# A change to a kernel

A Trainium2 kernel in raw Bass. Each change is traced through the code before it is run; then its result is given, and at the end why.

## The inputs

From the reference program:

~~~python
kernel_name = 'mk_gnn_resnorm_d4_gnn_r64_590b6a'
~~~

The reference program's inputs, by name, type and shape:

~~~text
x: float32 [50000, 256]
src: int32 [25000]
dst: int32 [25000]
edge_type_16: int32 [25000]
edge_type_24: int32 [25000]
edge_weight: float32 [25000]
L0_gnn_W: float32 [256, 512]
L0_gnn_gamma: float32 [256]
L0_gnn_beta: float32 [256]
L1_gnn_W1: float32 [16, 64, 4, 4]
L1_gnn_root1: float32 [256, 256]
L1_gnn_bias1: float32 [256]
L1_gnn_W2: float32 [16, 64, 4, 4]
L1_gnn_root2: float32 [256, 256]
L1_gnn_bias2: float32 [256]
L2_gnn_relation_emb: float32 [24, 256]
L2_gnn_fc_w: float32 [256, 512]
L2_gnn_fc_b: float32 [256]
L3_gnn_W1: float32 [256, 256]
L3_gnn_b1: float32 [256]
L3_gnn_W2: float32 [256, 256]
L3_gnn_b2: float32 [256]
~~~

## The kernel

This version passes the check below. Parts that the changes do not touch are left out, as marked.

~~~python
from contextlib import ExitStack
import math
import numpy as np
import concourse.bass as bass
from concourse import mybir
F32 = mybir.dt.float32
BF16 = mybir.dt.bfloat16
F16 = mybir.dt.float16
I32 = mybir.dt.int32
ALU = mybir.AluOpType
ACT = mybir.ActivationFunctionType
AX = mybir.AxisListType
P = 128
N_NODES, D, N_EDGES = 50000, 256, 25000
# ... lines 15 to 17 left out
HOP, OCT = 16, 8
ALL_ROWS = ROWS + HOP * P
# ... lines 20 to 23 left out
MAX_ITEMS = MAIN + 2 * (N_EDGES // (P + 1))
ITEM_CHUNKS = -(-(MAX_ITEMS + 3 * RING) // P)
ITEMS = ITEM_CHUNKS * P
R1, R2 = 16, 24
ROW = D + 2 * R2
# ... lines 29 to 40 left out
HOPS_FIXED = -(-TILES // HOP) - 1
OCTETS_FIXED = HOPS_FIXED * 2
LATER = -(-MAX_ITEMS // RING) * RING + 3 * RING - OCTETS_FIXED * OCT
LANDINGS = 3
# ... lines 45 to 50 left out
LOAD, STORE, LAST = range(3)
# ... lines 52 to 66 left out
        self.kind = sb("rel_kind", [1, CHUNKS], I32)
# ... lines 68 to 70 left out
        self.places = sb("places", [EP, 2, EC], I32)
class Phase:
# ... lines 73 to 83 left out
    def sb(self, name, shape, dt):
        return self.ctx.enter_context(self.nc.sbuf_tensor(f"{self.name}_{name}", shape, dt))
    def ps(self, name, shape, dt=F32):
        return self.ctx.enter_context(self.nc.psum_tensor(f"{self.name}_ps_{name}", shape, dt))
    def __exit__(self, *error):
        if error[0] is None:
# ... lines 90 to 92 left out
            for first, end in zip(firsts, ends):
                self.nc.gpsimd.sem_clear(range(first, end))
# ... lines 95 to 97 left out
    def __init__(self, sb, name, size=CHUNK_SLOTS * D):
        self.rows = sb(f"landing_{name}", [P, size], F32)
    def slots(self, count, width=D):
# ... lines 101 to 105 left out
def move_tiles(sp, graph, s, tiles, source, result, target, later=(), lead=0):
    streams = [(tiles, source, s["in_x"], s[s["x_done"]], lead)] + list(later)
# ... lines 108 to 117 left out
    rows = rows_of("store", LOAD, 0)
# ... lines 119 to 124 left out
    for stream in streams:
        for ahead in range(0, stream[4], RING):
            rows = rows_of("store", LOAD, ahead + RING)
            for k in range(min(RING, stream[4] - ahead)):
                load(stream, rows[k], k, ahead + k + 1)
    with sp.Fori(0, groups) as g:
        rows = rows_of("store", STORE, g * RING)
        next_rows = {n: rows_of(n, LOAD, (g + 1) * RING + n) for n in leads}
        for k in range(RING):
# ... lines 134 to 139 left out
            sp.dma_start(target[bass.ds(rows[k], P), :], result[:, k, :]).then_inc(s["stored"][k], 16)
# ... lines 141 to 149 left out
def gather_rows(pool, graph, s, index, gathered, source, extra=0, field=OTHER, count=N_NODES, between=None, wide=False, clear=False):
# ... lines 151 to 161 left out
        both = slice(slot, slot + 2)
# ... lines 163 to 190 left out
def ring_sems(ph, x_done, g_done="g_done", residual=False):
    s = {k: ph.sem(k) for k in ("zeroed", "out_ready", "passed", "index_copied")}
    s["in_x"] = [ph.sem(f"in_x{k}") for k in range(RING)]
    s["in_g"] = [ph.pool_dma_sem(f"in_g{k}") for k in range(PAIRS)]
    s["stored"] = [ph.sem(f"stored{k}") for k in range(RING)]
    if residual:
        s["in_res"] = [ph.sem(f"in_res{k}") for k in range(RING)]
# ... lines 198 to 200 left out
class Chain:
    def __init__(self, eng, sem):
        self.eng, self.sem, self.count = eng, sem, 0
    def step(self, instruction):
        self.count += 1
        instruction.then_inc(self.sem, 1)
        self.eng.wait_ge(self.sem, self.count)
# ... lines 208 to 237 left out
        self.before = sb("before", [P, P], BF16)
        self.not_before = sb("not_before", [P, P], BF16)
def make_constants(nc, c):
    with Phase(nc, "const") as ph:
        made, numbered, spared = ph.sem("made"), ph.sem("numbered"), ph.sem("spared")
        with nc.Block() as block:
# ... lines 244 to 250 left out
            def _(pool):
# ... lines 252 to 266 left out
                chain.step(pool.affine_select(out=c.before[:], in_=c.before[:], compare_op=ALU.is_ge, fill=1.0,
                                              base=0, pattern=[[-1, P]], channel_multiplier=1))
                chain.step(pool.affine_select(out=c.not_before[:], in_=c.not_before[:], compare_op=ALU.is_ge,
                                              fill=0.0, base=0, pattern=[[-1, P]], channel_multiplier=1))
class Tables:
# ... lines 272 to 276 left out
        self.base, self.end, self.tmp, self.tmp2, self.main, self.tile = (
            ph.sb(k, [P, ITEM_CHUNKS], F32) for k in ("base", "end", "tmp", "tmp2", "main", "tile"))
        self.junk = junk
        self.gi = ph.sb("gi", [P, 2], I32)
    def make(self, dve, c, graphs, chain):
# ... lines 282 to 286 left out
        for o in range(2):
# ... lines 288 to 294 left out
            mixed = slice(whole, whole + 1)
# ... lines 296 to 342 left out
def sort_edges(nc, c, arrays, graphs, relations, edges, item_records, item_rows, w, parts, a):
    src, dst, kind16, kind24, weight = arrays
    BATCH, WIDTH, JUNKS = 7, TILES + 1, 4
# ... lines 346 to 348 left out
    with Phase(nc, "sort") as ph:
# ... lines 350 to 370 left out
        def part_of(t, first, *shape):
            size = math.prod(shape)
            assert first + size <= RELATIONS * EC
            return t[:, first:first + size].rearrange("p (a b) -> p a b", b=shape[-1])
# ... lines 375 to 398 left out
        s_tab, s_rows, s_table = ph.sem("tab"), ph.sem("rows"), ph.sem("table")
# ... lines 400 to 403 left out
        with nc.Block() as block:
            @block.sync
            def _(sp):
# ... lines 407 to 412 left out
                loads = load_weights(nc, sp, s_weights, w, parts, a)
# ... lines 414 to 416 left out
                sp.wait_ge(s_weights, loads * 16)
            @block.vector
            def _(dve):
# ... lines 420 to 472 left out
                def find_rank(column):
                    for o in range(2):
# ... lines 475 to 477 left out
                        width = WIDTH + column
# ... lines 479 to 505 left out
                    chain.step(dve.scalar_tensor_tensor(b["count"][:], b["seed"][:], 2.0, b["seed"][:], ALU.is_ge, ALU.mult))
                    chain.step(dve.tensor_tensor_scan(b["end"][:], c.ones_row[:], b["count"][:], float(MAIN), ALU.mult, ALU.add))
                    chain.step(dve.tensor_tensor(b["base"][:], b["end"][:], b["count"][:], ALU.subtract))
# ... lines 509 to 587 left out
            def _(pool):
# ... lines 589 to 594 left out
                by_dst = Scatter(pool, s_dst, item_records[1][:], edges.places[:, 1, :], lambda column: rec[1][:, column, :])
# ... lines 596 to 616 left out
    def __init__(self, group, n, general=None):
        self.number = group * PAIRS + n
# ... lines 619 to 621 left out
        self.both = slice(self.slot, self.slot + 2)
        self.bank = self.slot // 2 % 2
        self.general = general if general is not None else isinstance(self.number, int) and self.number >= PAIRS_FIXED
# ... lines 625 to 643 left out
        for step, ahead in steps:
# ... lines 645 to 655 left out
        for step, ahead in steps:
# ... lines 657 to 663 left out
        for step, ahead in steps:
# ... lines 665 to 672 left out
        for step, ahead in steps:
# ... lines 674 to 680 left out
    def __init__(self, ph, name, eps, slots=RING):
# ... lines 682 to 717 left out
def mean_layer(nc, c, graph, w, gamma, beta, eps, x_in, x_both, x_out, edges, records, landing, unused):
    PAIRS_UNROLLED = TILES // RING * PAIRS
    with Phase(nc, "l0") as ph:
# ... lines 721 to 724 left out
        both = ph.sb("both", [P, HOP, 2 * D], F32)
# ... lines 726 to 728 left out
        ps_a = [ph.ps(f"a{k}", [P, 2 * D])[:, 0:D] for k in range(2)]
# ... lines 730 to 733 left out
        in_both = s["in_x"] + [ph.sem(f"in_x{k}") for k in range(RING, HOP)]
        s_records = [ph.pool_dma_sem(f"records{k}") for k in range(2)]
        inner, outer = Norm(ph, "inner", eps), Norm(ph, "outer", eps)
        with nc.Block() as block:
            @block.sync
            def _(sp):
# ... lines 740 to 745 left out
                for half in range(2):
                    rows = rows_of(load_regs, LOAD, half * RING)
# ... lines 748 to 752 left out
                with sp.Fori(0, hops) as g:
                    for half in range(2):
                        first = g * HOP + half * RING
                        rows = rows_of(store_regs, STORE, first)
                        next_rows = rows_of(load_regs, LOAD, first + HOP)
                        for k in range(RING):
                            sp.wait_ge(s["summed"], first + (k + 1))
                            load(next_rows[k], half * RING + k)
                            sp.wait_ge(s["out_ready"], first + (k + 1))
                            sp.dma_start(x_out[bass.ds(rows[k], P), :], result[:, k, :]).then_inc(s["stored"][k], 16)
# ... lines 763 to 769 left out
            def _(pool):
                by_dst = Scatter(pool, s_records, records[:], edges.places[:, 1, :], lambda column: edges.records[:, column, :])
# ... lines 772 to 778 left out
            def _(dve):
# ... lines 780 to 813 left out
                dve.memset(landing.slots(CHUNK_SLOTS)[:, RING:, :], 0.0).then_inc(s["rest_cleared"], 1)
# ... lines 815 to 852 left out
def count_edges_and_message(nc, c, graphs, all_node_rows, relations, records, name, blocks, x_in, messages, landing):
# ... lines 854 to 861 left out
    graph, node_rows = graphs[1], all_node_rows[1]
    assert FAST % P == 0 and FIRST_LOOK + 2 * FAST_GROUPS <= PAIRS_ALL
    with Phase(nc, name) as ph:
        R = CHUNK_RING
# ... lines 866 to 872 left out
        kind = ph.sb("kind", [P, RING, R1], BF16)
# ... lines 874 to 877 left out
        hot_t = ph.sb("hot_t", [P, 2, RING, P], F32)
        kind2 = ph.sb("kind2", [P, 2, RING, R1], F32)
        own = ph.sb("own", [P, 2, RING, R1], F32)
# ... lines 881 to 892 left out
        with nc.Block() as block:
            @block.sync
            def _(sp):
                rows = messages.rearrange("(c p) d -> p c d", p=P)
                def store(pair):
                    n = pair % (R // 2)
                    sp.wait_ge(s["message"], pair + 3)
                    sp.dma_start(rows[:, 2 * pair:2 * pair + 2, :], message[:, 2 * n:2 * n + 2, :]).then_inc(s_stored[n], 16)
# ... lines 901 to 920 left out
                with sp.Fori(FAST_GROUPS // 2, (groups + 1) // 2) as both:
                    for h in range(2):
                        first = sp.snap((both + 1) * 2 * RING + h * RING, min_val=0, max_val=ITEMS - RING)
                        sp.wait_ge(s["hot_t"], both * 2 + (h + 1))
# ... lines 925 to 950 left out
            def _(dve):
# ... lines 952 to 954 left out
                def make(item, half):
# ... lines 956 to 958 left out
                    kinds(kind[:, quad, :], item, HALF).then_inc(s["made"], 1)
# ... lines 960 to 965 left out
                def compare(g, odd):
                    if not odd:
                        dve.wait_ge(key_in[g % 2], (g // 2 + 1) * 16)
                    for k in range(odd * HALF, (odd + 1) * HALF):
# ... lines 970 to 972 left out
                        dve.tensor_scalar(same[:, j % 2, :], key_row[:, g % 2, k, :], key[:, j:j + 1], 0.0, ALU.is_equal, ALU.add,
                                          accum_out=graph.share[:, j:j + 1]).then_inc(s["compared"], 1)
                def look(j, h, lap):
                    dve.wait_ge(row_in[h], (lap - (FAST_GROUPS // 2 - 1)) * 16)
                    dve.sem_inc(s["passed"], 1)
                    dve.tensor_scalar(hot_t[:, h], row[:, h], c.item_id[:, 0:1], None, ALU.is_equal).then_inc(s["hot_t"], 1)
                    kinds(kind2[:, h], j, RING).then_inc(s["kind2"], 1)
                def take(j, g, h):
                    dve.wait_ge(s["looked"], g + 1)
                    dve.tensor_tensor(own[:, h], kind2[:, h], ps_e[h].rearrange("p (k r) -> p k r", r=R1), ALU.mult)\
                        .then_inc(s["own"], 1)
                    pass_wait(dve, s, s["own"], g + 1)
                    dve.tensor_reduce(graph.share[:, bass.ds(j, RING)], own[:, h], AX.X, ALU.add).then_inc(s["shared"], 1)
# ... lines 986 to 993 left out
                dve.memset(graph.share[:], 1.0).then_inc(s["chain"], 1)
# ... lines 995 to 1026 left out
                dve.tensor_scalar(graph.share[:], graph.share[:], 1.0, None, ALU.max).then_inc(s["chain"], 1)
# ... lines 1028 to 1049 left out
            def _(pe):
# ... lines 1051 to 1072 left out
                def count(g):
# ... lines 1074 to 1081 left out
                def look_up(g, h):
                    pe.load(last_regs, graph.table[0:1, LAST, bass.ds(g * RING, RING)])
                    pass_wait(pe, s, s["hot_t"], g + 1)
# ... lines 1085 to 1090 left out
                for q in range(2 * ITEM_CHUNKS):
# ... lines 1092 to 1096 left out
                    else:
                        first = q % ITEM_CHUNKS * P
# ... lines 1099 to 1102 left out
                pe.sem_inc(s["counted"], 2 * FAST_GROUPS)
# ... lines 1104 to 1121 left out
def message_phase(nc, c, relations, name, blocks, x_in, messages, landing):
    with Phase(nc, name) as ph:
        R = CHUNK_RING
# ... lines 1125 to 1136 left out
        with nc.Block() as block:
            @block.sync
            def _(sp):
                sp.dma_start(wide[:], blocks).then_inc(s_wide, 16)
                rows = messages.rearrange("(c p) d -> p c d", p=P)
# ... lines 1142 to 1220 left out
def relation_layer(nc, c, graph, name, root, bias, eps, x_in, messages, x_out, landing, residual=None, project=None):
    with Phase(nc, name) as ph:
# ... lines 1223 to 1237 left out
        s = ring_sems(ph, "turned", "b_done", residual is not None)
# ... lines 1239 to 1243 left out
        with nc.Block() as block:
            @block.sync
            def _(sp):
                later = () if residual is None else ((res, residual, s["in_res"], s["res_done"], 4 + 2 * r),)
# ... lines 1248 to 1252 left out
            def _(dve):
# ... lines 1254 to 1266 left out
                def add_bias(pair):
# ... lines 1268 to 1275 left out
                    else:
                        for j, k in pair.each():
                            pass_wait(dve, s, s["in_res"][k], (pair.lap + 1) * 16)
# ... lines 1279 to 1308 left out
            def _(act):
                def evacuate(pair):
# ... lines 1311 to 1314 left out
                    for j, k in pair.each():
                        act.activation(x_t[:, k, :], ps_x[pair.bank][:, k % 2, :], ACT.Copy,
                                       scale=graph.first[:, bass.ds(j, 1)]).then_inc(s["xt"], 1)
# ... lines 1318 to 1336 left out
            def _(pe):
                def turn(pair):
                    if not isinstance(pair.number, int) or pair.number > 1:
                        pe.wait_ge(s["xt"], pair.item - 2)
                    for j, k in pair.each():
                        pe.wait_ge(s["in_x"][k], (pair.lap + 1) * 16)
# ... lines 1343 to 1377 left out
def interaction_layer(nc, c, graph, w1, w2, bias, eps, x_in, x_out, landing):
    with Phase(nc, "l3") as ph:
# ... lines 1380 to 1389 left out
        ps_a, ps_x, ps_b = ([ph.ps(f"{n}{k}", [P, 2, D]) for k in range(2)] for n in "axb")
        both_bias = bias[:].unsqueeze(1).broadcast_to([P, 2, D])
        s = ring_sems(ph, "turned", "a_done", residual=True)
# ... lines 1393 to 1396 left out
        with nc.Block() as block:
            @block.sync
            def _(sp):
                move_tiles(sp, graph, s, x, x_in, result, x_out, ((res, x_in, s["in_res"], s["summed"], 2),), lead=8)
# ... lines 1401 to 1404 left out
            def _(dve):
# ... lines 1406 to 1440 left out
                def add(pair):
                    pair.wait(dve, s["inverted"])
                    for j, k in pair.each():
                        pass_wait(dve, s, s["in_res"][k], (pair.lap + 1) * 16)
# ... lines 1445 to 1470 left out
            def _(pe):
                def later(pair, n):
# ... lines 1473 to 1483 left out
                def turn(pair):
                    if later(pair, 2):
                        pe.wait_ge(s["xt"], pair.number - 1)
                    for j, k in pair.each():
                        pe.wait_ge(s["in_x"][k], (pair.lap + 1) * 16)
# ... lines 1489 to 1508 left out
class InverseRoot:
    def __init__(self, ph, name):
        self.v, self.log, self.y, self.a, self.b, self.root = (
            ph.sb(f"{name}_{k}", [P, HOP], F32) for k in ("v", "log", "y", "a", "b", "root"))
        self.have_v, self.logged, self.first, self.s_a, self.s_b, self.done = (
            ph.sem(f"{name}_{k}") for k in ("have_v", "logged", "first", "s_a", "s_b", "done"))
    def guess(self, act, shift, pair):
# ... lines 1516 to 1518 left out
        act.activation(self.y[:, pair.both], self.log[:, pair.both], ACT.Exp, scale=-0.5, bias=shift[:])\
            .then_inc(self.first, 1)
    def square(self, dve, pair):
        pair.wait(dve, self.first)
# ... lines 1523 to 1532 left out
class Octet:
    def __init__(self, group, n, general=None):
        self.number = group * 2 + n
        self.item = group * HOP + OCT * n
        self.base = OCT * (n % 2)
        self.half = n % 2
        self.lap = group + n // 2
        self.both = slice(self.base, self.base + OCT)
        self.dynamic = not isinstance(self.number, int)
        self.landing = self.half
        self.landings = self.lap + (1 - HOPS_FIXED + OCTETS_FIXED // LANDINGS)
        self.general = general if self.dynamic else self.number >= OCTETS_FIXED
        assert self.general is not None
        if not self.general and not self.dynamic:
            self.landing, self.landings = self.number % LANDINGS, self.number // LANDINGS + 1
        self.landed_at = slice(self.landing * OCT, (self.landing + 1) * OCT)
    def landed(self, loads):
        if self.general:
            return loads[1][self.half], (self.lap + (1 - HOPS_FIXED)) * (16 * OCT)
        return loads[0][self.half], (self.lap + 1) * 16
    def each(self):
        return [(self.item + q, self.base + q) for q in range(OCT)]
    def after(self, n):
        return self.dynamic or self.number >= n
    def wait(self, eng, sem):
        eng.wait_ge(sem, self.number + 1)
    def wait_items(self, eng, sem):
        eng.wait_ge(sem, self.item + OCT)
def load_hops(eng, graph):
    return (load_groups(eng, graph) + 1) // 2
def run_octets(eng, graph, steps):
    hops = load_hops(eng, graph)
    for n in range(-max(ahead for _, ahead in steps), 0):
        for step, ahead in steps:
            if n + ahead >= 0:
                step(Octet(0, n + ahead))
    for n in range(OCTETS_FIXED):
        for step, ahead in steps:
            step(Octet(0, n + ahead))
    with eng.Fori(HOPS_FIXED, hops) as g:
        for n in range(2):
            for step, ahead in steps:
# ... lines 1575 to 1602 stand in the diff
        ps_a = ps_s[:, 0:OCT * R2].rearrange("p (k r) -> p k r", r=R2)
        half_row = ROW // 2
        if last_hop:
            ps_g, ps_spare = ph.ps("g", [P, OCT, D]), ph.ps("spare", [P, 2 * D])[:, 0:TILES + 1]
# ... lines 1607 to 1612 stand in the diff
            if last_hop:
                return ps_g[:, q, :]
            if q == 7:
                return ps_s[:, OCT * R2:OCT * R2 + ROW]
            if q in (2, 5):
                return ps_g[:, q - q // 3 - 2:q - q // 3, ROW:ROW + half_row]
            return ps_g[:, q - q // 3, 0:ROW]
        def split(q):
            return not last_hop and q in (2, 5)
        def like_sums(q, rows):
            return rows.rearrange("p (a b) -> p a b", a=2) if split(q) else rows
        def parts_of(q):
            if not split(q):
                return [(sums(q), slice(0, width))]
            return [(sums(q)[:, a, :], slice(a * half_row, (a + 1) * half_row)) for a in range(2)]
        s = {k: ph.sem(k) for k in (
            "zeroed", "g_zeroed", "passed", "index_copied", "out_ready", "hot", "kind", "masked", "looked", "both", "own", "plain",
            "score", "e_done", "peak", "top", "wrapped", "old_top", "minus", "below", "empty", "shrunk", "chance", "p_turned", "made",
            "agg_done", "mixed", "added", "guarded", "squared", "summed",
            "scaled")}
        s["stored"] = [ph.sem(f"stored{k}") for k in range(HOP)]
        in_row = [ph.sem(f"in_row{k}") for k in range(2)]
        in_x, in_head, in_res = ([[ph.sem(f"{n}_{kind}{k}") for k in range(2)] for kind in ("fixed", "later")]
                                 for n in ("in_x", "in_head", "in_res"))
        in_g = [ph.pool_dma_sem(f"in_g{k}") for k in range(2 * LANDINGS)]
        inv = InverseRoot(ph, "inv")
        if last_hop:
            norm, inv2 = Norm(ph, "norm", None, HOP), InverseRoot(ph, "inv2")
        with nc.Block() as block:
            @block.sync
            def _(sp):
# ... lines 1644 to 1647 left out
                def load_names(octet):
                    if octet.after(2):
# ... lines 1650 to 1652 left out
                        sp.sem_inc(s["passed"], 1)
                    sp.dma_start(row[:, octet.both, :], node_rows[bass.ds(octet.item, OCT), :].partition_broadcast(P))\
                        .then_inc(in_row[octet.half], 16)
                def load_tiles(octet, target, source, columns, loads):
                    if octet.general:
                        rows = rows_of("load", LOAD, octet)
                        for q in range(OCT):
                            sp.dma_start(target[:, q, :], source[bass.ds(rows[q], P), columns]).then_inc(loads[1][octet.half], 16)
                    else:
# ... lines 1662 to 1672 stand in the diff
                    load_tiles(octet, head[:, octet.both, :], x_in, slice(D + R2, ROW), in_head)
                def load_res(octet):
                    if octet.after(1):
                        sp.wait_ge(s["summed"], octet.item)
                        sp.sem_inc(s["passed"], 1)
                    load_tiles(octet, res[:], residual, slice(0, D), in_res)
                def store(octet):
                    rows = rows_of("store", STORE, octet)
                    for q in range(OCT):
                        k = octet.base + q
                        if last_hop and q < SCALED_BY_DVE:
                            sp.wait_ge(s["scaled"], octet.number * SCALED_BY_DVE + (q + 1))
                        elif last_hop:
# ... lines 1686 to 1688 left out
                        sp.dma_start(x_out[bass.ds(rows[q], P), :], result[:, k, :]).then_inc(s["stored"][k], 16)
                hops = load_hops(sp, graph)
                for k in range(HOP):
                    sp.sem_inc(s["stored"][k], 16)
                for n in range(2):
                    load_names(Octet(0, n))
                    load_heads(Octet(0, n))
                    load_x(Octet(0, n))
                if last_hop:
                    load_res(Octet(0, 0))
                for n in (2, 3):
                    load_names(Octet(0, n))
                    load_heads(Octet(0, n))
                load_x(Octet(0, 2))
                load_names(Octet(0, 4))
                load_heads(Octet(0, 4))
                def serve(next_octet):
                    if last_hop:
                        load_res(next_octet(1))
                    load_x(next_octet(3))
                    load_names(next_octet(5))
                    load_heads(next_octet(5))
                    store(next_octet(0))
                LOOPED = (OCTETS_FIXED - 5) // 2
                with sp.Fori(0, LOOPED) as g:
                    for n in range(2):
                        serve(lambda ahead: Octet(g, n + ahead, general=False))
                for n in range(2 * LOOPED, OCTETS_FIXED):
                    serve(lambda ahead: Octet(0, n + ahead))
                with sp.Fori(HOPS_FIXED, hops) as g:
                    for n in range(2):
                        serve(lambda ahead: Octet(g, n + ahead, general=True))
                for k in range(HOP):
                    sp.wait_ge(s["stored"][k], (hops + 1) * 16)
# ... lines 1723 to 1729 stand in the diff
                    sp.wait_ge(in_row[h], (hops + (3 - h)) * 16)
                    sp.sem_inc(s["passed"], 1)
            @block.gpsimd
            def _(pool):
                limit = pool.alloc_register(f"limit_{name}")
                pool.reg_mov(limit, N_NODES - 1)
                if not last_hop:
                    for n in range(LANDINGS):
                        pool.memset(gathered[:, n * OCT:(n + 1) * OCT, :], 0.0).then_inc(s["g_zeroed"], 1)
                    pool.wait_ge(s["g_zeroed"], LANDINGS)
                def gather_by(octet, q, rows):
                    k = octet.landing * OCT + q
                    pool.indirect_dma_start(gathered[:, k, :], None, x_in[0:N_NODES, :], bass.IndirectOffsetOnAxis(ap=rows, axis=0),
                                            bounds_check=limit, oob_is_err=False).then_inc(in_g[k // 4], 16)
                def wait_free(octet, h):
                    places = 2 if octet.general else LANDINGS
                    if octet.after(places):
                        pool.wait_ge(s["agg_done"], octet.item + (h * 4 + 4 - places * OCT))
                        pool.sem_inc(s["passed"], 1)
                def gather(octet):
                    for h in range(2):
                        quad = slice(h * 4, h * 4 + 4)
# ... lines 1752 to 1771 left out
                with pool.Fori(fixed, hops) as g:
                    for h in range(2):
                        last = Octet(g + (2 - h), h, general=True)
                        for quad in range(2):
                            pool.wait_ge(in_g[last.landing * 2 + quad], last.landings * 64)
                            pool.sem_inc(s["passed"], 1)
                pool.wait_ge(in_g[2 * LANDINGS - 2], OCTETS_FIXED // LANDINGS * 64)
                pool.wait_ge(in_g[2 * LANDINGS - 1], OCTETS_FIXED // LANDINGS * 64)
            @block.vector
            def _(dve):
# ... lines 1782 to 1793 left out
                def find_kinds(o):
                    dve.tensor_tensor(kind[:, o.both, :],
                                      graph.meta[:, bass.ds(o.item, OCT), KIND].unsqueeze(2).broadcast_to([P, OCT, R2]),
                                      c.iota[:, 0:R2].unsqueeze(1).broadcast_to([P, OCT, R2]), ALU.is_equal)\
                        .then_inc(s["kind"], 1)
                def scores(o):
                    for h in range(2):
                        pass_wait(dve, s, in_g[o.landing * 2 + h], o.landings * 64)
                    o.wait(dve, s["looked"])
                    dve.tensor_tensor(both[:], ps_a, gathered[:, o.landed_at, D:D + R2], ALU.add).then_inc(s["both"], 1)
                    pass_wait(dve, s, s["kind"], o.number + 1)
                    o.wait(dve, s["both"])
                    dve.tensor_tensor(own[:], both[:], kind[:, o.both, :], ALU.mult).then_inc(s["own"], 1)
                    o.wait(dve, s["own"])
                    dve.tensor_reduce(plain[:], own[:], AX.X, ALU.add).then_inc(s["plain"], 1)
# ... lines 1809 to 1811 left out
                def guard(o):
                    pass_wait(dve, s, s["chance"], o.item + OCT)
                    if o.general:
                        o.wait(dve, s["empty"])
                        dve.tensor_tensor(guarded[:, o.half, :], share[:, o.both], empty[:, o.half, :], ALU.add)\
                            .then_inc(s["guarded"], 1)
                    else:
                        dve.scalar_tensor_tensor(guarded[:, o.half, :], peak[:, o.both], FLOOR, share[:, o.both], ALU.is_le, ALU.add)\
                            .then_inc(s["guarded"], 1)
                def add_self(o, h):
                    first, end = halves[h]
                    if h == 0:
                        pass_wait(dve, s, s["guarded"], o.number + 1)
                        pass_wait(dve, s, *o.landed(in_x))
                    if not last_hop and o.after(2):
                        pass_wait(dve, s, s["out_ready"], o.item + (end + 1 - HOP))
# ... lines 1828 to 1834 stand in the diff
                        return
                    first, end = halves[h]
                    if h == 0:
                        pass_wait(dve, s, s["shrunk"], o.number + 1)
                    pass_wait(dve, s, s["mixed"], o.item + end)
                    for j, k in o.each()[first:end]:
                        q = k % OCT
                        dve.wait_ge(s["added"], j + 1)
                        dve.scalar_tensor_tensor(z[:, k, :], z[:, (k - 1) % HOP, :], shrink[:, o.half, q:q + 1], z[:, k, :],
                                                 ALU.mult, ALU.add).then_inc(s["added"], 1)
                def maximum(o):
                    o.wait(dve, s["e_done"])
                    dve.tensor_reduce(peak[:, o.both], ps_e[:], AX.X, ALU.max).then_inc(s["peak"], 1)
                    if not o.general:
# ... lines 1849 to 1852 left out
                    if o.after(1):
                        pass_wait(dve, s, s["wrapped"] if o.half == 0 else s["top"], o.lap if o.half == 0 else o.number)
                    o.wait(dve, s["peak"])
                    dve.tensor_tensor_scan(top[:, o.base + 1:o.base + 1 + OCT], restart[:, bass.ds(o.item - OCTETS_FIXED * OCT, OCT)], peak[:, o.both],
                                           top[:, o.base:o.base + 1], ALU.add, ALU.max).then_inc(s["top"], 1)
                    o.wait(dve, s["top"])
                    dve.tensor_tensor(old_top[:], top[:, o.both], restart[:, bass.ds(o.item - OCTETS_FIXED * OCT, OCT)], ALU.add)\
                        .then_inc(s["old_top"], 1)
                    dve.tensor_scalar(below[:, o.half, :], top[:, o.base + 1:o.base + 1 + OCT], -1.0, -FLOOR, ALU.mult, ALU.min)\
                        .then_inc(s["below"], 1)
                    dve.tensor_scalar(empty[:, o.half, :], top[:, o.base + 1:o.base + 1 + OCT], FLOOR, None, ALU.is_le)\
# ... lines 1864 to 1867 left out
                    if o.half == 1:
                        dve.tensor_copy(top[:, 0:1], top[:, HOP:HOP + 1]).then_inc(s["wrapped"], 1)
# ... lines 1870 to 1872 left out
                def add_residual(o):
                    pass_wait(dve, s, inv.done, o.number + 1)
                    pass_wait(dve, s, *o.landed(in_res))
# ... lines 1876 to 1898 left out
                dve.tensor_scalar(restart[:], graph.keep[:, OCTETS_FIXED * OCT:OCTETS_FIXED * OCT + LATER], -2 * MASK, 2 * MASK, ALU.mult, ALU.add).then_inc(s["zeroed"], 1)
                dve.wait_ge(s["zeroed"], 2)
                dve.sem_inc(s["added"], OCTETS_FIXED * OCT + 1)
                for n in ("top", "old_top", "empty", "minus"):
                    dve.sem_inc(s[n], OCTETS_FIXED)
# ... lines 1904 to 1918 left out
            def _(act):
                def measure(o, first, n):
                    for j, k in o.each()[first:first + n]:
                        if o.general:
                            act.wait_ge(s["added"], j + 2)
                        else:
                            act.wait_ge(s["mixed"], j + 1)
# ... lines 1926 to 1959 left out
                act.sem_inc(s["shrunk"], OCTETS_FIXED)
# ... lines 1961 to 1971 left out
            def _(pe):
                def wait_sums(o, q):
                    if o.after(1):
                        pe.wait_ge(s["mixed"], o.item + (bank_end(q) - OCT))
                def aggregate(o, n):
                    if n % 2 == 0:
                        pe.wait_ge(s["made"], o.number * 2 + (n // 2 + 1))
                        pe.wait_ge(in_g[o.landing * 2 + n // 2], o.landings * 64)
                        pe.sem_inc(s["passed"], 1)
                    for j, k in o.each()[2 * n:2 * n + 2]:
                        q = k % OCT
                        wait_sums(o, q)
                        for out, cols in parts_of(q):
                            last = pe.matmul(out, hot[:, q, :], gathered[:, o.landing * OCT + q, cols], start=True, stop=True)
                        last.then_inc(s["agg_done"], 1)
                def spread(o, h):
# ... lines 1988 to 1990 left out
                    first = o.base + h * 4
                    if o.after(1):
                        pe.wait_ge(s["made"], o.number * 2 + (h - 1))
                    pe.matmul(ps_e[:, h * 4:h * 4 + 4, :], c.ident_b[:], mask[:, first:first + 4, :], start=True, stop=False)
                    for q in range(4):
                        last = pe.matmul(ps_e[:, h * 4 + q, :], score[:, first + q:first + q + 1].broadcast_to([P, P]),
                                         c.ident[:], start=False, stop=(q == 3))
                    if h == 1:
                        last.then_inc(s["e_done"], 1)
                def turn_chances(o, h):
                    pe.wait_ge(s["chance"], o.item + h * 4 + 4)
                    for q in range(4):
                        last = pe.transpose(ps_e[:, h * 4 + q, :], chance[:, h * 4 + q, :], c.ident[:])
# ... lines 2004 to 2017 stand in the diff
                if last_hop:
                    steps = [(part(aggregate, 0), 1), (part(aggregate, 1), 1), (part(aggregate, 2), 1), (part(spread, 0), 2),
                             (part(aggregate, 3), 1), (part(spread, 1), 2), (look_up, 3), (part(fill, 14), 2),
                             (part(turn_chances, 0), 2), (part(turn_chances, 1), 2)]
                else:
                    steps = [(part(aggregate, 0), 1), (part(aggregate, 1), 1), (part(spread, 0), 2), (part(spread, 1), 2),
                             (part(aggregate, 2), 1), (part(aggregate, 3), 1), (part(turn_chances, 0), 2), (look_up, 3),
                             (part(turn_chances, 1), 2)]
                run_octets(pe, graph, steps)
class Weights:
    def __init__(self, sb):
        self.heads = sb("heads_w", [P, 2, 2 * R2], F32)
        self.heads_bias = sb("heads_bias", [P, OCT, R2], F32)
# ... lines 2031 to 2039 left out
class WeightParts:
    def __init__(self, sb):
        self.fc = sb("fc", [P, 2, 2 * D + 1], F32)
        self.rel = sb("rel", [P, 2, R2], F32)
        self.bias2 = sb("bias2", [P, D], F32)
def load_weights(nc, sp, s_weights, w, parts, a):
    halves = "(b p) o -> p b o"
    loads = ((w.l0[:], a["L0_gnn_W"].rearrange(halves, p=P)),
# ... lines 2048 to 2064 left out
def combine_weights(nc, c, w, parts, graph, records):
    with Phase(nc, "weights") as ph:
# ... lines 2067 to 2070 left out
        with nc.Block() as block:
# ... lines 2072 to 2085 left out
            def _(pe):
                for f in range(2):
                    for side in range(2):
                        out = ps_h[:, (f * 2 + side) * R2:(f * 2 + side + 1) * R2]
                        first = (1 - side) * D + f * P
# ... lines 2091 to 2095 left out
def build(nc, a, out):
    def dram(name, shape, dt=F32):
        return nc.dram_tensor(name, shape, dt).ap()
    with ExitStack() as ctx:
        def sb(name, shape, dt):
            return ctx.enter_context(nc.sbuf_tensor(name, shape, dt))
        c, w = Constants(sb), Weights(sb)
        graphs = [Graph(sb, "by_src", False), Graph(sb, "by_dst", True)]
        by_src, by_dst = graphs
# ... lines 2105 to 2107 left out
        node_rows = [dram(f"node_rows{o}", (ITEMS, P), F16) for o in range(2)]
        x1, h, x3 = (dram(n, (ALL_ROWS, D)) for n in ("x1", "h", "x3"))
        x2, z = (dram(n, (ALL_ROWS, ROW)) for n in ("x2", "z"))
        with ExitStack() as first:
            def sb_first(name, shape, dt):
                return first.enter_context(nc.sbuf_tensor(name, shape, dt))
# ... lines 2114 to 2117 left out
            with ExitStack() as prep:
                def sb_prep(name, shape, dt):
                    return prep.enter_context(nc.sbuf_tensor(name, shape, dt))
# ... lines 2121 to 2123 left out
                sort_edges(nc, c, [a[n] for n in ("src", "dst", "edge_type_16", "edge_type_24", "edge_weight")],
                           graphs, relations, edges, item_records, item_rows, w, parts, a)
                combine_weights(nc, c, w, parts, by_src, item_records[0])
            landing = Landing(sb_first, "first")
            mean_layer(nc, c, by_src, w.l0, w.gamma, w.beta, w.eps, a["x"], a["x_both"], x1, edges, item_records[1], landing,
                       by_dst.meta)
            count_edges_and_message(nc, c, graphs, node_rows, relations, item_records[1], "ma", a["L1_gnn_W1"], x1,
                                    messages, landing)
            relation_layer(nc, c, by_dst, "l1a", w.root[0], w.bias[0], w.eps, x1, messages, h, landing)
            message_phase(nc, c, relations, "mb", a["L1_gnn_W2"], h, messages, landing)
# ... lines 2134 to 2141 stand in the diff
    x = np.zeros((ALL_ROWS, D), np.float32)
    x[:N_NODES] = a["x"]
    a["x"] = x
    for k, other in (("src", NO_NODE), ("dst", NO_NODE), ("edge_type_16", R1), ("edge_type_24", R2), ("edge_weight", 0)):
        a[k] = np.concatenate([a[k], np.full(EP * EC - N_EDGES, other, a[k].dtype)])
    a["x_both"] = np.concatenate([x, x.reshape(-1, P, 2, P).transpose(0, 3, 2, 1).reshape(ALL_ROWS, D)], axis=1)
    for k in ("L0_gnn_W", "L2_gnn_relation_emb", "L3_gnn_W1", "L3_gnn_W2"):
        a[k] = a[k].T
    for k in ("L1_gnn_W1", "L1_gnn_W2"):
# ... lines 2151 to 2155 left out
def kernel(**inputs):
# ... lines 2157 to 2160 left out
    aps = {k[3:]: nc.dram_tensor(k, v.shape, mybir.dt.from_np(v.dtype), kind="ExternalInput").ap()
           for k, v in arrays.items()}
    out = nc.dram_tensor("out", (ALL_ROWS, D), F32, kind="ExternalOutput").ap()
# ... lines 2164 to 2166 left out
~~~

## The check

Each version is built for the chip and then run in the instruction-level simulator with its race detector on. The run must end, and the outputs must be finite and agree with the reference within bounds. A version can fail by a data race, a semaphore race, a deadlock, NaN or inf, wrong values, a read of memory that it has not written, or a refusal by the build. The simulator fills memory that was never written with NaN and refuses most reads of bytes that still belong to an earlier tile.

## Change 1, to the kernel above

~~~diff
--- before.py
+++ after.py
@@ -1575,28 +1575,29 @@
                 step(Octet(g, n + ahead, general=True))
 def part(step, n):
     return lambda o: step(o, n)
-def attention_hop(nc, c, graph, name, node_rows, w, x_in, x_out, landing, residual=None):
+def attention_hop(nc, c, graph, name, node_rows, w, x_in, x_out, landing, unused, residual=None):
     last_hop = residual is not None
     width = D if last_hop else ROW
     with Phase(nc, name) as ph:
-        x = ph.sb("x", [P, HOP, width], F32)
-        head = ph.sb("head", [P, HOP, R2], F32)
+        x = ph.sb("x", [P, HOP if last_hop else LANDINGS * OCT, width], F32)
+        head = ph.sb("head", [P, HOP, R2], F32) if last_hop else None
         gathered = landing.slots(LANDINGS * OCT, ROW)
         index = ph.sb("index", [P, 2, OCT], I32)
         row = ph.sb("row", [P, HOP, P], F16)
         hot_t = ph.sb("hot_t", [P, HOP, P], F32)
         mask = ph.sb("mask", [P, HOP, P], BF16)
-        kind = ph.sb("kind", [P, HOP, R2], F32)
+        def part_of(rows, first, count):
+            return rows[:, first * R2:(first + count) * R2].rearrange("p (k r) -> p k r", r=R2)
+        kind, both, own = (part_of(unused[0], first, count) for first, count in ((0, HOP), (HOP, OCT), (HOP + OCT, OCT)))
+        restart = unused[1][:, 0:LATER]
         chance, hot = ph.sb("chance", [P, OCT, P], F32), ph.sb("hot", [P, OCT, P], F32)
         z = ph.sb("z", [P, HOP, width], F32)
         result = ph.sb("result", [P, HOP, width], F32)
-        both, own = ph.sb("both", [P, OCT, R2], F32), ph.sb("own", [P, OCT, R2], F32)
         plain, score, old_top = ph.sb("plain", [P, OCT], F32), ph.sb("score", [P, HOP], F32), ph.sb("old_top", [P, OCT], F32)
         peak, top = ph.sb("peak", [P, HOP], F32), ph.sb("top", [P, HOP + 1], F32)
         minus, shrink, below, empty, guarded = (ph.sb(k, [P, 2, OCT], F32) for k in ("minus", "shrink", "below", "empty", "guarded"))
         share, total_sq = (ph.sb(k, [P, HOP], F32) for k in ("share", "total_sq"))
         squares = ph.sb("squares", [P, OCT, D], BF16)
-        restart = ph.sb("restart", [P, LATER], F32)
         res = ph.sb("res", [P, OCT, D], F32) if last_hop else None
         ps_e = ph.ps("e", [P, OCT, P])
         ps_s = ph.ps("s", [P, 2 * D])
@@ -1607,6 +1608,10 @@
         else:
             ps_g = ph.ps("g", [P, 5, 2 * D])
         halves = ((0, 4), (4, OCT)) if last_hop else ((0, 3), (3, OCT))
+        def x_places(o):
+            return o.both if last_hop else o.landed_at
+        def own_projection(o, q):
+            return head[:, o.base + q, :] if last_hop else x[:, o.landing * OCT + q, D + R2:ROW]
         def bank_end(q):
             return (q | 1) + 1 if last_hop else 3 if q < 3 else 6 if q < 6 else q + 1
         def sums(q):
@@ -1662,11 +1667,14 @@
                         tiles = source[bass.ds(octet.item * P, OCT * P), :].rearrange("(k p) d -> p k d", p=P)
                         sp.dma_start(target, tiles[:, :, columns]).then_inc(loads[0][octet.half], 16)
                 def load_x(octet):
-                    if octet.after(2):
-                        sp.wait_ge(s["mixed"], (octet.number - 1) * OCT)
+                    places = 2 if last_hop or octet.general else LANDINGS
+                    if octet.after(places):
+                        sp.wait_ge(s["mixed"], (octet.number - (places - 1)) * OCT)
                         sp.sem_inc(s["passed"], 1)
-                    load_tiles(octet, x[:, octet.both, :], x_in, slice(0, width), in_x)
+                    load_tiles(octet, x[:, x_places(octet), :], x_in, slice(0, width), in_x)
                 def load_heads(octet):
+                    if not last_hop:
+                        return
                     if octet.after(2):
                         sp.wait_ge(s["looked"], octet.number - 1)
                         sp.sem_inc(s["passed"], 1)
@@ -1723,7 +1731,7 @@
                     sp.sem_inc(s["passed"], 1)
                 with sp.Fori(HOPS_FIXED, hops) as g:
                     for h in range(2):
-                        for loads, later in ((in_x, 2), (in_head, 4)) + (((in_res, 0),) if last_hop else ()):
+                        for loads, later in ((in_x, 2),) + (((in_head, 4), (in_res, 0)) if last_hop else ()):
                             sp.wait_ge(*Octet(g + (later + 2 - 2 * h) // 2, h, general=True).landed(loads))
                             sp.sem_inc(s["passed"], 1)
                 for h in range(2):
@@ -1828,7 +1836,7 @@
                     for j, k in o.each()[first:end]:
                         q = k % OCT
                         dve.wait_ge(s["agg_done"], o.item + bank_end(q))
-                        dve.scalar_tensor_tensor(like_sums(q, z[:, k, :]), like_sums(q, x[:, k, :]),
+                        dve.scalar_tensor_tensor(like_sums(q, z[:, k, :]), like_sums(q, x[:, x_places(o).start + q, :]),
                                                  guarded[:, o.half, q:q + 1], sums(q), ALU.mult, ALU.add).then_inc(s["mixed"], 1)
                 def add_up(o, h):
                     if not o.general:
@@ -2004,14 +2012,15 @@
                     last.then_inc(s["p_turned"], 1)
                 def look_up(o):
                     o.wait(pe, s["hot"])
-                    pe.wait_ge(*o.landed(in_head))
+                    pe.wait_ge(*o.landed(in_head if last_hop else in_x))
                     if o.after(1):
                         pe.wait_ge(s["both"], o.number)
                     if not last_hop and o.after(2):
                         pe.wait_ge(s["mixed"], (o.number - 1) * OCT)
                     pe.matmul(ps_s[:, 0:OCT * R2], c.ident[:], w.heads_bias[:].rearrange("p k r -> p (k r)"), start=True, stop=False)
                     for j, k in o.each():
-                        last = pe.matmul(ps_a[:, k % OCT, :], hot_t[:, k, :], head[:, k, :], start=False, stop=(k % OCT == OCT - 1))
+                        last = pe.matmul(ps_a[:, k % OCT, :], hot_t[:, k, :], own_projection(o, k % OCT),
+                                         start=False, stop=(k % OCT == OCT - 1))
                     last.then_inc(s["looked"], 1)
                 def fill(o, n):
                     keep_busy(pe, c, ps_spare, n)
@@ -2134,8 +2143,8 @@
             relation_layer(nc, c, by_dst, "l1b", w.root[1], w.bias[1], w.eps, h, messages, x2, landing, residual=x1,
                            project=w.heads)
         landing = Landing(sb, "last", LANDINGS * OCT * ROW)
-        attention_hop(nc, c, by_src, "l2a", node_rows[0], w, x2, z, landing)
-        attention_hop(nc, c, by_src, "l2b", node_rows[0], w, z, x3, landing, residual=x2)
+        attention_hop(nc, c, by_src, "l2a", node_rows[0], w, x2, z, landing, (by_dst.share, by_dst.first))
+        attention_hop(nc, c, by_src, "l2b", node_rows[0], w, z, x3, landing, (by_dst.share, by_dst.first), residual=x2)
         interaction_layer(nc, c, by_dst, w.l3[0], w.l3[1], w.l3_bias, w.eps, x3, out, landing)
 def laid_out(inputs):
     a = {k: np.asarray(v) for k, v in inputs.items()}
~~~

### Trace

1. The hunks, in order.
   - Signature: `attention_hop` gains `unused`.
   - `x`: 24 places (`LANDINGS * OCT`) instead of 16 when `last_hop` is false. `head` exists only in the last hop.
   - `kind`, `both`, `own` and `restart` become views of `unused[0]` and `unused[1]`.
   - New helpers: `x_places(o)` and `own_projection(o, q)`.
   - `load_x`: waits with `places` of 2 or 3 and writes at `x_places(octet)`. `load_heads` returns early in the first hop.
   - Final sync waits: `in_head` is dropped for the first hop.
   - The `mixed` instruction on the vector engine reads `x[:, x_places(o).start + q, :]`.
   - `look_up` waits on `in_x` and reads `own_projection` in the first hop.
   - The calls pass `(by_dst.share, by_dst.first)`.

2. Constants. N_NODES = 50000 over 128 gives 391 tiles, so `HOPS_FIXED = -(-TILES // HOP) - 1` is 25 - 1 = 24 if TILES is 391, and `OCTETS_FIXED` is 48. RING is 8, as `half * RING` over HOP 16 shows. `LOOPED = (OCTETS_FIXED - 5) // 2` is 21.

3. The views. `kind` takes columns 0 to 383, `both` 384 to 575 and `own` 576 to 767, with no overlap among them. `kind`, `both` and `own` are each written by the vector engine before they are read, and `restart` is written by `dve.tensor_scalar(restart[:], graph.keep[...]...)` ahead of the loop. `graph` here is `by_src`, whereas the borrowed buffers belong to `by_dst`. Whether the last layer still needs `by_dst.share` or `by_dst.first` stands in lines left out, as do their declared widths. No finding rests on them.

4. Space. `x` grows by 8 × 304 × 4 = 9728 bytes per partition. `head`, `kind`, and `both` with `own` return 1536 each, and `restart` returns LATER × 4. The growth is a few KiB, and the total cannot be formed from the printed lines.

5. The projection operand. `x[:, place, D + R2:ROW]` is 24 columns, since ROW = D + 48. `load_x` in the first hop moves `slice(0, width)` with width ROW, so those columns arrive with the tile. It is an fp32 SBUF moving operand of the same shape as `head[:, k, :]`, and `landed(in_x)` replaces the `in_head` wait. The operand is legal, provided the place is the one that was loaded.

6. Is it the same place? `x_places` gives `o.landed_at`, built from `self.landing`. In `Octet`, `self.landing = self.half` is the default. Only under `if not self.general and not self.dynamic` does it become `self.number % LANDINGS`. So a static fixed octet uses number mod 3, while a dynamic octet uses its half, even when `general=False`.

7. Who uses which? Consumers go through `run_octets`: `for n in range(OCTETS_FIXED): ... step(Octet(0, n + ahead))`. The number is a Python int, so the tensor and vector engines read place number % 3. The loader runs `with sp.Fori(0, LOOPED) as g: for n in range(2): serve(lambda ahead: Octet(g, n + ahead, general=False))`. A `with` body is traced once, so `g` is a runtime value and `dynamic` is true. The loader therefore writes at half × 8, for octets 3 to 44.

8. First loads by hand.
   - The preamble loads octets 0, 1 and 2 as static: places 0, 1, 2, which are slots 0-7, 8-15, 16-23. These match the readers.
   - Trip g = 0, n = 0: `load_x(next_octet(3))`. Number 3, half 1, landing 1, slots 8-15. Since `general` is False, `places` is 3 and `after(3)` is true for a dynamic octet, so the wait is `mixed >= (3 - 2) * 8 = 8`. That proves octet 0 was mixed, not octet 1.
   - Octet 1 lives in slots 8-15 and is read by the vector instruction `x[:, x_places(o).start + q, :]` for its own eight items, after `mixed` reaches 8.
   - The old wait would have been `mixed >= 16`, which covered octet 1.

9. Does something else on the sync queue order that write behind octet 1's mixing? Before it stand `load_x(Octet(0, 2))`, with no wait now since `after(3)` is false for 2, then `load_names(Octet(0, 4))`, whose wait is in lines left out. Its job is to free the `row` places of octet 2. That is name-comparison work for octet 2, which likely runs ahead of octet 1's mixing, as `look_up` runs three octets ahead on the tensor engine. A wait tied to it gives no order after octet 1's `mixed` instructions. `load_heads` returns at once in this hop. `store(octet 0)` comes after `load_x(3)` within `serve`. So nothing printed orders the DMA write after those reads.

10. Follow octet 3 on the readers' side. Its static object has landing 3 % 3 = 0, slots 0-7. The wait is `in_x[0][1] >= (1 + 1) * 16 = 32`, met by the dynamic load into slots 8-15. The read then takes octet 0's rows, or those of octet 4: at g = 0, n = 1, octet 4 has half 0, slots 0-7, and waits for `mixed >= 16` only. Octet 3's `look_up` also waits for `mixed >= (3 - 1) * 8 = 16`, and it too reads slots 0-7. A middle octet, say 20 (g = 8, n = 1): written to slots 0-7 and read at 20 % 3 = 2, slots 16-23, which were last written by octet 2. The last looped octet, 44, likewise goes to place 0 and is read at place 2.

11. Could the gathered rows have masked such a split before? Those places are indexed by consumers and by the gather code, whose fixed part is partly left out. The sync loop never indexed them, so `landed_at` was not used from a dynamic fixed octet in the printed sync code. The old `octet.both` was right for both kinds, because `base` depends only on `n % 2`.

12. The counting semaphore. Octets 1 and 3 share `in_x[0][1]`. `look_up(1)` runs at n = -2 in `run_octets`, ahead of `aggregate` of octet 0 at n = -1. So the tensor engine has seen 16 before `mixed` can reach 8 and octet 3's load starts. The loader's waits lead back only to earlier octets, so no cycle appears and a deadlock is not indicated.

13. The general octets use half on both sides with `places` 2. Octet 48 goes to slots 0-7 after `mixed >= 47 * 8`, when octet 45 (45 % 3 = 0) is done. That boundary holds.

14. Weighing. Two faults share one cause: the runtime-looped loader picks x places by half, while the unrolled readers pick them by number mod 3. Wrong values would follow at octet 3, since the wrong rows are mixed. Met earlier, and present on every schedule as a missing order, is the DMA of octet 3 into slots 8-15 against the vector engine's reads of octet 1. With the race detector on, a data race in hop "l2a" is the expected first failure.

Verdict before the run: it fails with a data race (chance of passing: 3 in 100).

### Result

The version failed with a data race.

~~~text
RaceCondition: Single-core race (core 0)
READ(l2a_x) without proper synchronization with prior op WRITE(l2a_x) that updates l2a_in_x_fixed1 to 32, but this READ only waited on l2a_in_x_fixed1 >= 16 since its last clear or decrement (816 increments before that are not counted). The prior op is SDMA packets on HWDGE queue of SP (qSPDynamicHW) engines 0,1,2,3,4,5,6,7,8,9,10,11,12,13,14,15 (#3137 on engine 0).
Prior Instruction I-21286 :  SP DMACopy out=[dt.float32@l2a_x_set+2432:[[7296, 128], [304, 8], [1, 304]], R64[SP_bcreg0_lo:SP_bcreg0_hi]] in=[dt.float32@x2_set:R[SP_tmp_21284][[304, 128], [38912, 8], [1, 304]], R64[SP_bcreg0_lo:SP_bcreg0_hi]] queue=qSPDynamicHW mode=Copy oob_is_err=True cce_op=AluOpType.bypass single_packet=False ant_dge_precooked=True  update:S[l2a_in_x_fixed1]+=16
Current Instruction I-23422 : DVE TensorScalarPtr wait:S[l2a_agg_done]>=11 out=[dt.float32@l2a_z_set+2432:[[4864, 128], [1, 304]]] in=[dt.float32@l2a_x_set+2432:[[7296, 128], [1, 304]], dt.float32@l2a_guarded_set+8:[[16, 128], [1, 1]], dt.float32@l2a_ps_g_set:[[2560, 128], [1, 304]]] op0=AluOpType.mult reverse0=False op1=AluOpType.add reverse1=False apply_transpose=False is_tensor_scalar_addr=False is_scalar_tensor_tensor=True is_tensor_tensor_scan=False negate_second_output=False  update:S[l2a_mixed]++1
~~~

## Trying a fix

Steps 7 to 9 found it: l2a_in_x_fixed1 reaching 32 is octet 3's load, written at l2a_x_set+2432, place 1; I-23422 is octet 1's first mixing there. The looped loader must use the readers' places; serving fixed octets with integer numbers supplies `number % LANDINGS`.

~~~diff
--- before.py
+++ after.py
@@ -1718,9 +1718,5 @@
                     load_heads(next_octet(5))
                     store(next_octet(0))
-                LOOPED = (OCTETS_FIXED - 5) // 2
-                with sp.Fori(0, LOOPED) as g:
-                    for n in range(2):
-                        serve(lambda ahead: Octet(g, n + ahead, general=False))
-                for n in range(2 * LOOPED, OCTETS_FIXED):
+                for n in range(OCTETS_FIXED):
                     serve(lambda ahead: Octet(0, n + ahead))
                 with sp.Fori(HOPS_FIXED, hops) as g:
~~~

Octet 3 now lands in octet 0's place, after `mixed >= 8`; `look_up` of octet 1 precedes octet 0's `aggregate`, so the shared count stays ordered. Octet 48 still enters place 0 after octet 45. The six static octets already used this path. Remaining risks are the longer sync program, its registers in the left-out `rows_of`, and borrowed `by_dst` buffers that a later layer might need. These are modest. Chance of passing: 82 in 100.

The patched version passed the check.

The pass confirms in the simulator, with no run on a chip, that static loader octets end the race. This is a cure: loader and readers now use the same place. It gives up the sync engine's fixed-octet loop in both hops, although the last hop uses `o.both` for x and did not need that. The forecast's doubts about left-out `rows_of` and the `by_dst` buffers brought no failure.

## Why change 1 failed

The rule comes from the code: loader and reader must choose one place, and the reuse wait must free that place's last reader. Before the change, `octet.both` gave the same slots for runtime and integer octets, and a wait of two places back covered them. The values on a chip would be wrong too: by the Trainium skill's DMA page the issuing sequencer, not the DMA engine, does the waiting, and its wait for `mixed >= 8` does not hold octet 3's load behind octet 1's reads. Octet 3 also reads slots 0-7 although its rows went to 8-15 (not run).

The trace in hindsight. The verdict was right. Steps 6 to 9 decided it, and the message shows the pair that they name. The recounts agree: octets 3 to 44 are looped, octet 20 is written to place 0 and read at place 2, and octet 48 waits for 376, past octet 45.

The second fault, octet 3 reading the wrong rows, was not reported by itself, since the race stopped the run. It is absent from the patched version, where both sides use number % 3 for the fixed octets. That pass also settles the doubts of steps 3 and 4, borrowed buffers and space, for the build and simulator. Step 9 took the left-out wait of `load_names` to give no order, and the message bears that out.

To carry over. When a ring's number of places, or the rule that picks a place, changes, evaluate the place helper for each way an item is built, runtime-looped and unrolled, on both loader and reader. Then check that each reuse wait covers the last reader of the place really written.
